# Gated expert feed-forward with layer norms around causal attention, per sequence

A Trainium2 kernel in raw Bass, and a series of changes to it. Each change is traced through the code, then its result is given.

The kernel pipelines NSEQ sequences: iteration i runs the first expert feed-forward ("A") of sequence i and the second ("B") of sequence i - 3, with the attention stages of the sequences between spread over the same iterations. `drive` emits three straight-line iterations, a register loop over pairs of iterations, and a straight-line tail up to i = NSEQ + 2, where stages whose sequence is not `live()` are skipped. The tensor engine does matmuls and transposes into PSUM; the scalar, vector and gpsimd engines copy, normalise and split operands into high and low parts; the sync engine issues the transfers. Buffers are shared by phase: `on`, the normalised attention output, is the same memory as `xn["A"]`. All ordering comes from counting semaphores, where `wait(eng, name, b, k)` targets b.n * per + k (plus b.reg * 2 * per in the register loop, and capped at NSEQ * per outside it), and from each engine's own instruction order.

## The inputs

The reference program's inputs, by name, type and shape:

~~~text
L0_attn_x: float32 [16, 512, 256]
L0_attn_Wq: float32 [256, 256]
L0_attn_Wkv: float32 [256, 512]
L0_attn_Wo: float32 [256, 256]
L0_ffn_gate_W: float32 [256, 4]
L0_ffn_gate_b: float32 [4]
L0_ffn_W1: float32 [4, 256, 256]
L0_ffn_b1: float32 [4, 256]
L0_ffn_g1: float32 [4, 256]
L0_ffn_be1: float32 [4, 256]
L0_ffn_W2: float32 [4, 256, 256]
L0_ffn_b2: float32 [4, 256]
L0_ffn_g2: float32 [4, 256]
L0_ffn_be2: float32 [4, 256]
~~~

## The kernel

This version passes the check below. Parts that the changes do not touch are left out, as marked.

~~~python
import concourse.bass as bass
from concourse import mybir
from contextlib import ExitStack
def macaron_kernel(nc, x, Wq, Wkv, Wo, gate_W, gate_b, W1, b1, g1, be1, W2, b2, g2, be2, out):
    fp32, fp32r, bf16 = mybir.dt.float32, mybir.dt.float32r, mybir.dt.bfloat16
    ALU, ACT, AX = mybir.AluOpType, mybir.ActivationFunctionType, mybir.AxisListType
    NSEQ, S, D = x.shape
    NEXP = gate_W.shape[1]
    P = 128
    H, HD = 16, D // 16
    T = S // P
    C = D // P
    HC = H // C
    QUAD = 4
    SCALE = float(HD) ** -0.5
    LN_EPS = 1e-5
    MASKED = -1e30
    NBLK = T * (T + 1) // 2
    WIDE = NBLK * P
    QPART = (0, 0, 0, 1, 1, 2)
    KPART = (0, 1, 2, 0, 1, 0)
    G = len(QPART)
    KR = G * HD
    MCOL = {3: 0, 2: 4 * P, 0: 7 * P, 1: 8 * P}
    ECOL = {0: 0, 1: 4 * P, 3: 7 * P, 2: 8 * P}
    ctx = ExitStack()
    with ctx:
        def sb(name, shape, dt=fp32):
            return ctx.enter_context(nc.sbuf_tensor(name, shape, dt))
        def ps(name, shape, dt=fp32):
            return ctx.enter_context(nc.psum_tensor(name, shape, dt))
        WKD = NEXP * C * D
# ... lines 33 to 51 left out
        xn = {k: sb(f"xn{k}", [P, T, D]) for k in "AB"}
        xn["Q"], on = xn["B"], xn["A"]
        xt = {k: [sb(f"xt{k}_{p}", [P, C, S], fp32r) for p in "hl"] for k in "AB"}
        xt["Q"], xt["O"] = xt["A"], xt["B"]
# ... lines 56 to 87 left out
        NPT = 5
        O_HF = T * D
        O_U = O_HF + C * S
        O_QK = O_U + T * D
        N_QK = 3 * C * S // 2
        O_R = O_QK + 2 * N_QK
# ... lines 94 to 111 left out
        per = {}
        sem = {}
        def mk(name, n):
            per[name] = n
            sem[name] = ctx.enter_context(nc.semaphore(name))
# ... lines 117 to 151 left out
        mk("keep", 16)
        mk("resid", 16)
        mk("qk", 2 * C)
        mk("p1", 2 * C)
        mk("r1", 2 * C)
        mk("p2", 2 * C)
        mk("p3", 2 * C)
        mk("v", 2)
        mk("va", 2)
        mk("spread", 16 * 2 * G * HC)
        mk("m", H)
        mk("bm", H)
        mk("nm", 1)
        mk("nsp", 3)
        mk("nr", 2)
        mk("nt", 1)
        mk("ntc", 1)
        mk("nd", 16 * 3)
        mk("s", H)
        mk("e", H)
        mk("o", QUAD)
        mk("oc", QUAD)
        mk("ott", QUAD)
        mk("rd", QUAD)
        mk("on", QUAD)
        mk("xtO", C)
        mk("xhO", C)
        mk("xlO", C)
        mk("w", 2)
        mk("x2", 1)
        for n in ("cld", "cpool", "cdve", "settled", "cmisc"):
            mk(n, 0)
        class Seq:
            def __init__(self, n, reg=None):
                self.n, self.reg = n, reg
                self.s = n % 2
            def __sub__(self, k):
                return Seq(self.n - k, self.reg)
            def live(self):
                return self.reg is not None or 0 <= self.n < NSEQ
        def wait(eng, name, b, k=None):
            n = per[name]
            k = n if k is None else k
            v = b.n * n + k
            if b.reg is None:
                v = min(v, NSEQ * n)
                if v > 0:
                    eng.wait_ge(sem[name], v)
            else:
                assert v >= 0
                eng.wait_ge(sem[name], b.reg * (2 * n) + v)
        def settled(eng):
            eng.sem_inc(sem["settled"], 1)
        def inc(ins, name):
            return ins.then_inc(sem[name], 16 if name in ("load", "store", "keep", "resid", "spread", "nd") else 1)
        def units(i):
            a, b = i, i - 3
            return [(k, q, e) for e in range(NEXP) for k, q in (("A", a), ("B", b)) if q.live()]
        st_a = qs[0][:, :, :].rearrange("p h s -> p (h s)").bitcast(fp32)
        st_c = qs[1][:, :, :].rearrange("p h s -> p (h s)").bitcast(fp32)
        SWO = C * 3 * D
        SG = SWO + C * D
        st_w1, st_w2 = st_a[:, 0:WKD], st_a[:, WKD:2 * WKD]
        st_qkv, st_wo, st_g = st_c[:, 0:SWO], st_c[:, SWO:SG], st_c[:, SG:SG + C * NEXP]
        BROW = (0, 32)
        st_b = [t_[r:r + 3, :, :].rearrange("p t n -> p (t n)") for r, t_ in zip(BROW, (acc["B"], xn["B"]))]
        rowsum = sb("rowsum", [P, 2, NEXP * C])
        bsum = sb("bsum", [64, 2, NEXP])
        bpart = qkp[0].rearrange("p a c s -> p a (c s)")
        def drive(eng, iteration):
            first = 3
            loops = (NSEQ - first) // 2 if NSEQ > first else 0
            for i in range(first):
                iteration(Seq(i))
            if loops:
                with eng.Fori(0, loops) as r:
                    for o in range(2):
                        iteration(Seq(first + o, r))
            for i in range(first + 2 * loops, NSEQ + 3):
                iteration(Seq(i))
        NLOAD = 8 + 6 + 2 * C + 2
        NPOOL = 9 + NEXP - 1 + 5 + 4
        NDVE = 2 * (6 + 3 * 2 + 2) + 10
        MISC_PER = 4
        block = ctx.enter_context(nc.Block())
        @block.sync
        def _(eng):
            n = [0]
            def cld(dst, src):
                n[0] += 1
                eng.dma_start(dst, src, allow_slow_non_contiguous=True).then_inc(sem["cld"], 16)
            cld(acc["A"][:, :, :], x[0, :, :].rearrange("(t p) d -> p t d", p=P))
            cld(st_w1.rearrange("p (a n) -> p a n", n=D), W1.rearrange("e (c p) n -> p (e c) n", p=P))
            cld(st_w2.rearrange("p (a n) -> p a n", n=D), W2.rearrange("e (c p) n -> p (e c) n", p=P))
            cld(st_qkv.rearrange("p (c n) -> p c n", c=C)[:, :, 0:D], Wq.rearrange("(c p) n -> p c n", p=P))
            cld(st_qkv.rearrange("p (c n) -> p c n", c=C)[:, :, D:3 * D], Wkv.rearrange("(c p) n -> p c n", p=P))
            cld(st_wo.rearrange("p (c n) -> p c n", c=C), Wo.rearrange("(c p) n -> p c n", p=P))
            cld(st_g.rearrange("p (c n) -> p c n", c=C), gate_W.rearrange("(c p) n -> p c n", p=P))
            cld(gb[:, :], gate_b.rearrange("(n o) -> n o", o=1))
            for m, b in enumerate((b1, b2)):
                for r in range(3):
                    cld(st_b[m][r:r + 1, :], b.rearrange("(o e) n -> o (e n)", o=1))
            for c in range(C):
                cld(g1c[:, :, c], g1[:, c * P:(c + 1) * P].rearrange("e p -> p e"))
                cld(be1c[:, :, c], be1[:, c * P:(c + 1) * P].rearrange("e p -> p e"))
            for dst, src in ((g2b, g2), (be2b, be2)):
                cld(dst[:, :, :].rearrange("p e n -> p (e n)"),
                    src.rearrange("(o e) n -> o (e n)", o=1).broadcast_to([P, NEXP * D]))
            assert n[0] == NLOAD, (n, NLOAD)
            def rows(t, b):
                v = t[b.n, :, :] if b.reg is None else \
                    t[bass.ds(b.reg * 2 + b.n, 1), :, :].rearrange("o s d -> (o s) d")
                return v.rearrange("(t p) d -> p t d", p=P)
            def iteration(i):
                b = i
                if b.live():
                    wait(eng, "accA", b)
                    settled(eng)
                    inc(eng.dma_start(rows(out, b), acc["A"][:, :, :]), "keep")
                b = i - 3
                if b.live():
                    wait(eng, "accB", b)
                    settled(eng)
                    inc(eng.dma_start(rows(out, b), acc["B"][:, :, :]), "store")
                b = Seq(i.n + 1, i.reg)
                if b.live():
                    wait(eng, "keep", i)
                    settled(eng)
                    wait(eng, "xnQ", i)
                    settled(eng)
                    inc(eng.dma_start(acc["A"][:, :, :], rows(x, b)), "load")
                b = i - 2
                if b.live():
                    wait(eng, "keep", b)
                    settled(eng)
                    wait(eng, "x2", b - 1)
                    settled(eng)
                    wait(eng, "o", b)
                    settled(eng)
                    inc(eng.dma_start(res[:, :, :], rows(out, b)), "resid")
                b = i - 1
                if b.live():
                    wait(eng, "ntc", b)
                    settled(eng)
                    for p in range(3):
                        inc(eng.dma_start(qs[b.s][KR + p:KR + p + 1, :, :], nmt[p * H:(p + 1) * H, :]), "nd")
                b = i
                if b.live():
                    wait(eng, "s", b - 2)
                    settled(eng)
                    for n_, (src, dst, parts) in enumerate(((qkp[0], qs, QPART), (qkp[1], ks, KPART))):
                        wait(eng, "p3", b, C * (n_ + 1))
                        settled(eng)
                        for hc in range(HC):
                            for g in range(G):
                                inc(eng.dma_start(dst[b.s][g * HD:(g + 1) * HD, hc::HC, :],
                                                  src[hc * HD:(hc + 1) * HD, parts[g], :, :]), "spread")
            drive(eng, iteration)
            wait(eng, "store", Seq(NSEQ - 1))
            wait(eng, "load", Seq(NSEQ - 2))
            wait(eng, "spread", Seq(NSEQ - 1))
        @block.gpsimd
        def _(eng):
            cp = [0]
            def step(ins):
                cp[0] += 1
                ins.then_inc(sem["cpool"], 1)
                eng.wait_ge(sem["cpool"], cp[0])
            step(eng.memset(identf[:, :], 0.0))
            step(eng.affine_select(out=identf[:, :], in_=identf[:, :], compare_op=ALU.not_equal, fill=1.0,
                                   base=0, pattern=[[-1, P]], channel_multiplier=1))
            step(eng.tensor_copy(identb[:, :], identf[:, :]))
            step(eng.memset(mask_q[:, :], 0.0))
            step(eng.affine_select(out=mask_q[:, :], in_=mask_q[:, :], compare_op=ALU.is_ge, fill=MASKED,
                                   base=0, pattern=[[-1, P]], channel_multiplier=1))
            step(eng.memset(mask_k[:, :], 0.0))
            step(eng.affine_select(out=mask_k[:, :], in_=mask_k[:, :], compare_op=ALU.is_ge, fill=MASKED,
                                   base=0, pattern=[[1, P]], channel_multiplier=-1))
            step(eng.memset(neghalf[:, :], -0.5))
            step(eng.memset(lower[:, :, :, :], 0.0))
            for e in range(NEXP):
                if e:
                    step(eng.memset(lower[:, :, e, 0:e], 1.0))
            for m, r in enumerate(BROW):
                step(eng.memset(ones3[m][:, :], 0.0))
                step(eng.memset(ones3[m][r:r + 3, :], 1.0))
            step(eng.memset(bias[:, :, :], 0.0))
            for s in range(2):
                step(eng.memset(ks[s][64:P, :, :], 1.0))
                step(eng.memset(va[s][:, :, :, HD:HD + 1], 1.0))
            assert cp[0] == NPOOL, (cp, NPOOL)
            def inv_std(src, tmp, dst, names, b, k, scale):
                settled(eng)
                inc(eng.tensor_scalar(tmp, src, scale, LN_EPS, ALU.mult, ALU.add), names[0])
                wait(eng, names[0], b, k)
                inc(eng.tensor_tensor(dst, tmp, neghalf[:, 0:T], ALU.pow), names[1])
            def ln(k, b):
                wait(eng, f"ln{k}", b)
                inv_std(mv[k][:, :, 1], rtmp[k][:, :], rstd[k][:, :], (f"lt{k}", f"lr{k}"), b, 1, 1.0)
            def iteration(i):
                us = units(i)
                for s in range(len(us) + 2):
                    if s < len(us):
                        k, b, e = us[s]
                        wait(eng, f"ysq{k}", b, e + 1)
                        wait(eng, f"n{k}", b, 2 * e)
                        inv_std(ss1[k][:, :], tmp1[k][:, :], rs1[k][:, :], (f"yt{k}", f"yrs{k}"), b, e + 1, 1.0 / D)
                    if s >= 2:
                        k, b, e = us[s - 2]
                        wait(eng, f"zsq{k}", b, e + 1)
                        if e == 0:
                            wait(eng, f"gd{k}", b)
                            wait(eng, f"init{k}", b)
                        inv_std(ss2[k][:, :], tmp2[k][:, :], rs2[k][:, :], (f"zt{k}", f"zrs{k}"), b, e + 1, 1.0 / D)
                        wait(eng, f"zrs{k}", b, e + 1)
                        wait(eng, f"u{k}", b, e)
                        inc(eng.tensor_tensor(wst[k][:, :], rs2[k][:, :], wgt[k][:, :, e], ALU.mult), f"za{k}")
                    if 1 <= s <= len(us):
                        k, b, e = us[s - 1]
                        for c in range(C):
                            wait(eng, f"hh{k}", b, 2 * e + c + 1)
                            inc(eng.tensor_tensor(hl[:, c, :], hf[:, c, :], hh[:, c, :].bitcast(fp32),
                                                  ALU.subtract), f"hl{k}")
# ... lines 375 to 396 left out
            def high(k, b, last=None):
                for c in range(C):
                    wait(eng, f"xt{k}", b, c + 1)
                    inc(eng.activation(xt[k][0][:, c, :], tps[:, c, :], ACT.Copy), f"xh{k}")
# ... lines 401 to 485 left out
            def o_copy(b, g):
                wait(eng, "o", b, g + 1)
                wait(eng, "ott", b, g)
                inc(eng.activation(ot[:, :], ops, ACT.Copy), "oc")
# ... lines 490 to 492 left out
        def _(eng):
            eng.wait_ge(sem["cld"], 16 * NLOAD)
            eng.wait_ge(sem["cpool"], NPOOL)
            cd = [0]
            def step(ins):
                cd[0] += 1
                ins.then_inc(sem["cdve"], 1)
                eng.wait_ge(sem["cdve"], cd[0])
            for m, (st, w) in enumerate(((st_w1, w1), (st_w2, w2))):
                v = st.rearrange("p (a n) -> p a n", n=D)
                step(eng.tensor_reduce(rowsum[:, m, :], v, AX.X, ALU.add))
                step(eng.tensor_scalar(rowsum[:, m, :], rowsum[:, m, :], -1.0 / D, None, ALU.mult))
                step(eng.tensor_tensor(v, v, rowsum[:, m, :].unsqueeze(2).broadcast_to([P, NEXP * C, D]), ALU.add))
                b = st_b[m].rearrange("p (a n) -> p a n", n=D)
                bs = bsum[BROW[m]:BROW[m] + 3, m, :]
                step(eng.tensor_reduce(bs, b, AX.X, ALU.add))
                step(eng.tensor_scalar(bs, bs, -1.0 / D, None, ALU.mult))
                step(eng.tensor_tensor(b, b, bs.unsqueeze(2).broadcast_to([3, NEXP, D]), ALU.add))
                r0 = BROW[m]
                dst = bias[r0:r0 + 3, :, :].rearrange("p e n -> p (e n)")
                bp = bpart[r0:r0 + 3, :, :]
                for r in range(3):
                    step(eng.tensor_copy(bp[:, r, :], st_b[m]))
                    if r < 2:
                        step(eng.tensor_tensor(st_b[m], st_b[m], bp[:, r, :], ALU.subtract))
                    if r == 0:
                        step(eng.tensor_scalar(dst, bp[:, 0, :], identf[r0:r0 + 3, r0:r0 + 1], None, ALU.mult))
                    else:
                        step(eng.scalar_tensor_tensor(out=dst, in0=bp[:, r, :], scalar=identf[r0:r0 + 3, r0 + r:r0 + r + 1], in1=dst,
                                                      op0=ALU.mult, op1=ALU.add))
            for st, w in ((st_w1, w1), (st_w2, w2), (st_qkv, wqkv), (st_wo, wo), (st_g, gw)):
                flat = [w_[:, :, :, :].rearrange("p e c n -> p (e c n)") if len(w_.shape) == 4 else
                        w_[:, :, :].rearrange("p c n -> p (c n)") for w_ in w]
                step(eng.tensor_copy(flat[0], st))
                step(eng.tensor_tensor(flat[1], st, flat[0].bitcast(fp32), ALU.subtract))
            assert cd[0] == NDVE, (cd, NDVE)
            def ln(k, b, src):
                for t in range(T):
                    ins = eng.bn_stats(out=st6[k][:, t, :], in_=src[:, t, :])
                inc(ins, f"lb{k}")
                wait(eng, f"lb{k}", b)
                settled(eng)
                for t in range(T):
                    ins = eng.bn_aggr(out=mv[k][:, t, :], in_=st6[k][:, t, :])
                inc(ins, f"ln{k}")
            def ln_out(k, b, src):
                wait(eng, f"lr{k}", b)
                for t in range(T):
                    ins = eng.tensor_scalar(xn[k][:, t, :], src[:, t, :], mv[k][:, t, 0:1], rstd[k][:, t:t + 1],
                                            ALU.subtract, ALU.mult)
                inc(ins, f"xn{k}")
            def low(k, b):
                for c in range(C):
                    wait(eng, f"xh{k}", b, c + 1)
                    inc(eng.tensor_tensor(xt[k][1][:, c, :], tps[:, c, :], xt[k][0][:, c, :].bitcast(fp32),
                                          ALU.subtract), f"xl{k}")
            def gate(i, k, b):
                n = [0]
                if (i - 1).live():
                    wait(eng, "p3", i - 1)
                def g(ins, w=True):
                    inc(ins, f"gd{k}")
                    n[0] += 1
                    if w:
                        wait(eng, f"gd{k}", b, n[0])
                wait(eng, f"g{k}", b)
                inc(eng.tensor_scalar(gt, tps[0:NEXP, 0, :], gb[:, 0:1], None, ALU.add), f"gt{k}")
                wait(eng, f"gtt{k}", b)
                g(eng.tensor_copy(gs[k][:, :, :], tps[:, 1, 0:T * NEXP].rearrange("p (t e) -> p t e", e=NEXP)))
                eng.tensor_reduce(gmax[k][:, :], gs[k][:, :, :], AX.X, ALU.max).then_inc(sem["cmisc"], 1)
                waitmisc(b)
                g(eng.tensor_tensor(gcmp[:, :, 0, :], gs[k][:, :, :],
# ... lines 565 to 573 left out
                g(eng.scalar_tensor_tensor(out=gexp[k][:, :, :], in0=grank[k][:, :, :], scalar=1.5,
                                           in1=gexp[k][:, :, :], op0=ALU.is_lt, op1=ALU.mult))
                eng.tensor_reduce(gsum[k][:, :], gexp[k][:, :, :], AX.X, ALU.add).then_inc(sem["cmisc"], 1)
                waitmisc(b)
                g(eng.reciprocal(gsum[k][:, :], gsum[k][:, :]))
# ... lines 579 to 583 left out
            def waitmisc(b):
                misc["n"] += 1
                v = misc["n"]
                if misc["reg"] is None:
                    eng.wait_ge(sem["cmisc"], v)
                else:
                    eng.wait_ge(sem["cmisc"], misc["reg"] * misc["per"] + v)
            def iteration(i):
                if i.reg is None and misc["reg"] is not None:
                    misc["n"] += misc["per"] * (misc["loops"] - 1)
                    misc["reg"] = None
                if i.reg is not None:
                    misc["reg"], misc["per"], misc["loops"] = i.reg, 2 * MISC_PER, (NSEQ - 3) // 2
                us = units(i)
                for k, b in (("A", i), ("B", i - 3)):
# ... lines 599 to 681 left out
                                                res[:, 2 * j:2 * j + 2, :], ALU.add)
                    inc(ins, "x2")
                    wait(eng, "x2", e_)
                    ln("B", e_, acc["B"])
                if nxt.live():
                    wait(eng, "load", i)
                    ln("A", nxt, acc["A"])
                if i.live():
                    for n_ in range(2 * C):
                        wait(eng, "p1", i, n_ + 1)
                        if n_:
                            wait(eng, "p3", i, n_)
                        inc(eng.tensor_tensor(qkr, bank[:, n_ % 4, :], qkp[n_ // C][:, 0, n_ % C, :],
                                              ALU.subtract), "r1")
                    for j in range(2):
                        wait(eng, "v", i, j + 1)
                        inc(eng.tensor_copy(va[i.s][:, 2 * j:2 * j + 2, :, 0:HD],
                                            bank[:, 6 + j, :].rearrange("p (t h d) -> p t h d", t=2, h=H)), "va")
                if e_.live():
                    if i.live():
                        wait(eng, "xtQ", i)
                    ln_out("B", e_, acc["B"])
                if nxt.live():
                    if e_.live():
                        wait(eng, "xtO", e_)
                    ln_out("A", nxt, acc["A"])
                    low("A", nxt)
                if e_.live():
                    low("B", e_)
            def normalise(b, g):
                if g == 0:
                    wait(eng, "xtO", b - 1)
                    if (b - (-2)).live():
                        wait(eng, "xtA", b - (-2))
                wait(eng, "ott", b, g + 1)
                v = rps.rearrange("p (t q d) -> p t q d", t=T, q=QUAD)
                inc(eng.reciprocal(rden[:, :, :], v[:, :, :, HD]), "rd")
                wait(eng, "rd", b, g + 1)
                inc(eng.tensor_tensor(on[:, :, g * QUAD * HD:(g + 1) * QUAD * HD].rearrange("p t (q d) -> p t q d", q=QUAD),
                                      v[:, :, :, 0:HD], rden[:, :, :].unsqueeze(3).broadcast_to([P, T, QUAD, HD]),
                                      ALU.mult), "on")
            ln("A", Seq(0), acc["A"])
            ln_out("A", Seq(0), acc["A"])
            low("A", Seq(0))
            drive(eng, iteration)
        @block.tensor
        def _(eng):
            eng.wait_ge(sem["cpool"], NPOOL)
            eng.wait_ge(sem["cdve"], NDVE)
            PROD = ((0, 0), (0, 1), (1, 0))
            def xpose(k, b):
                wait(eng, f"xn{k}", b)
                for c in range(C):
                    for t in range(T):
                        mm = eng.transpose(tps[:, c, t * P:(t + 1) * P], xn[k][:, t, c * P:(c + 1) * P], identf[:, :])
                    inc(mm, f"xt{k}")
            def tokens(out_, lhs, rhs, m=None, e=None):
                n = 0
                for c in range(C):
                    for a, w in PROD:
                        n += 1
                        mm = eng.matmul(out_, lhs(a, c), rhs(w, c), start=(n == 1),
                                        stop=(n == 3 * C and m is None))
                if m is not None:
                    mm = eng.matmul(out_, ones3[m][:, :], bias[:, e, :], start=False, stop=True)
                return mm
            def iteration(i):
                us = units(i)
                for k, b in (("A", i), ("B", i - 3)):
                    if not b.live():
                        continue
                    wait(eng, f"xl{k}", b)
                    free_t(i, k)
                    n = 0
                    for c in range(C):
                        for a, w in PROD:
                            n += 1
                            mm = eng.matmul(tps[0:NEXP, 0, :], gw[w][:, c, :], xt[k][a][:, c, :], start=(n == 1),
                                            stop=(n == 3 * C))
                    inc(mm, f"g{k}")
                    wait(eng, f"gt{k}", b)
                    settled(eng)
                    for t in range(T):
                        mm = eng.transpose(tps[:, 1, t * NEXP:(t + 1) * NEXP], gt[:, t * P:(t + 1) * P],
                                           identf[0:NEXP, 0:NEXP])
                    inc(mm, f"gtt{k}")
                    wait(eng, f"gd{k}", b, 1)
                for s in range(len(us) + 2):
                    if s < len(us):
                        k, b, e = us[s]
                        for t in range(T):
                            if t % 2 == 0 and e:
                                wait(eng, f"n{k}", b, 2 * (e - 1) + t // 2 + 1)
                            mm = tokens(yps[k][:, t // 2, (t % 2) * D:(t % 2 + 1) * D],
                                        lambda a, c: xt[k][a][:, c, t * P:(t + 1) * P],
                                        lambda w, c: w1[w][:, e, c, :], 0, e)
                            if t % 2:
                                inc(mm, f"y{k}")
                    if 1 <= s <= len(us):
                        k, b, e = us[s - 1]
                        wait(eng, f"n{k}", b, 2 * e + 2)
                        if s >= 2:
                            kk, bb, ee = us[s - 2]
                            wait(eng, f"hf{kk}", bb, 2 * ee + 2)
                        for c in range(C):
                            for t in range(T):
                                mm = eng.transpose(tps[:, c, t * P:(t + 1) * P], yn[:, t, c * P:(c + 1) * P],
                                                   identf[:, :])
                            inc(mm, f"t{k}")
                    if s >= 2:
                        k, b, e = us[s - 2]
                        wait(eng, f"hl{k}", b, 2 * e + 2)
# ... lines 794 to 816 left out
                            w_ = (t + 1) * P
                            eng.matmul(mps[:, o:o + w_], qs[m.s][0:KR, h, t * P:(t + 1) * P], ks[m.s][0:KR, h, 0:w_],
                                       start=True, stop=False)
                            mm = eng.matmul(mps[:, o + w_ - P:o + w_], identb[:, :], mask_q[:, :], start=False,
                                            stop=True)
                        inc(mm, "m")
                    if e_.live():
                        if h == 0:
                            wait(eng, "nd", e_)
                            wait(eng, "va", e_)
                        else:
                            wait(eng, "e", e_, h)
                        for j in (0, 1, 3, 2):
                            o = ECOL[j]
                            w_ = S - j * P
                            eng.matmul(eps_[:, o:o + w_], ks[e_.s][0:KR + 3, h, j * P:(j + 1) * P],
                                       qs[e_.s][0:KR + 3, h, j * P:S], start=True, stop=False)
                            mm = eng.matmul(eps_[:, o:o + P], identb[:, :], mask_k[:, :], start=False, stop=True)
                        inc(mm, "s")
                        if h % QUAD == 0 and h >= QUAD:
                            pv(e_, h // QUAD - 1)
                        if h % QUAD == 2 and h >= QUAD:
                            o_back(e_, h // QUAD - 1)
                if e_.live():
                    pv(e_, QUAD - 1)
                    o_back(e_, QUAD - 1)
                if m.live():
                    wait(eng, "nsp", m)
                    if e_.live():
                        wait(eng, "on", e_)
                    settled(eng)
                    r16 = rps.bitcast(bf16)
                    for t in range(T):
                        mm = eng.transpose(r16[0:3 * H, t * P:(t + 1) * P],
                                           nmp[:, t, :, :].rearrange("p a h -> p (a h)"), identb[:, :])
                    inc(mm, "nt")
                nxt = Seq(i.n + 1, i.reg)
                if e_.live():
                    wait(eng, "e", e_)
                    wait(eng, "on", e_)
                    for c in range(C):
                        for t in range(T):
                            mm = eng.transpose(tps[:, c, t * P:(t + 1) * P], on[:, t, c * P:(c + 1) * P], identf[:, :])
                        inc(mm, "xtO")
                if i.live():
                    if e_.live():
                        wait(eng, "xlO", e_)
                    xpose("Q", i)
                if m.live():
                    wait(eng, "ntc", m)
                if e_.live():
                    wait(eng, "xlO", e_)
                    wait(eng, "oc", e_)
                    for t in range(T):
                        mm = tokens(bank[:, 6 + t // 2, (t % 2) * D:(t % 2 + 1) * D],
                                    lambda a, c: xt["O"][a][:, c, t * P:(t + 1) * P], lambda w, c: wo[w][:, c, :])
                        if t % 2:
                            inc(mm, "w")
                if i.live():
                    wait(eng, "xlQ", i)
                    if m.live():
                        wait(eng, "bm", m)
                    for n_ in range(2 * C):
                        n = 0
                        for c in range(C):
                            for a, w in PROD:
                                n += 1
                                mm = eng.matmul(bank[:, n_, :], wqkv[w][:, c, n_ * P:(n_ + 1) * P],
                                                xt["Q"][a][:, c, :], start=(n == 1), stop=(n == 3 * C))
                        inc(mm, "qk")
# ... lines 887 to 903 left out
            def free_t(i, k):
                if k == "A":
                    if (i - 3).live():
                        wait(eng, "xlB", i - 3)
                elif i.live():
                    wait(eng, "gdA", i, 1)
            def pv(b, g):
                wait(eng, "e", b, (g + 1) * QUAD)
                if g:
                    wait(eng, "oc", b, g)
                for j in range(T):
                    for q in range(QUAD):
                        h = g * QUAD + q
                        mm = eng.matmul(ops[q * 32:q * 32 + HD + 1, j * P:S], va[b.s][:, j, h, :],
                                        pt[:, h % NPT, ECOL[j]:ECOL[j] + S - j * P],
                                        start=(j == 0), stop=(j == T - 1))
                inc(mm, "o")
            def o_back(b, g):
                wait(eng, "oc", b, g + 1)
                if g:
                    wait(eng, "on", b, g)
                for t in range(T):
                    mm = eng.transpose(rps[:, t * P:(t + 1) * P], ot[:, t * P:(t + 1) * P], identf[:, :])
                inc(mm, "ott")
            xpose("A", Seq(0))
            drive(eng, iteration)
_INS = ['L0_attn_x', 'L0_attn_Wq', 'L0_attn_Wkv', 'L0_attn_Wo', 'L0_ffn_gate_W', 'L0_ffn_gate_b', 'L0_ffn_W1',
        'L0_ffn_b1', 'L0_ffn_g1', 'L0_ffn_be1', 'L0_ffn_W2', 'L0_ffn_b2', 'L0_ffn_g2', 'L0_ffn_be2']
def kernel(**inputs):
# ... lines 933 to 938 left out
    for name in _INS:
        a = _np.ascontiguousarray(inputs[name])
        arrays[f"in_{name}_dram"] = a
        args.append(nc.dram_tensor(f"in_{name}_dram", a.shape, _mybir.dt.from_np(a.dtype), kind="ExternalInput").ap())
    shape = inputs['L0_attn_x'].shape
    args.append(nc.dram_tensor("out_0_dram", shape, _mybir.dt.float32, kind="ExternalOutput").ap())
# ... lines 945 to 948 left out
~~~

## The check

Each version is built for the chip and then run in the instruction-level simulator with its race detector on. The run must end, and the outputs must be finite and agree with the reference within bounds. A version can fail by a data race (a PSUM bank conflict among them), a semaphore race, a deadlock, NaN or inf, wrong values, a read of memory that it has not written, or a refusal by the build. The simulator fills memory that was never written with NaN and refuses most reads of bytes that still belong to an earlier tile.

## Change 1, to the kernel above

~~~diff
--- before.py
+++ after.py
@@ -179,7 +179,7 @@
         mk("xlO", C)
         mk("w", 2)
         mk("x2", 1)
-        for n in ("cld", "cpool", "cdve", "settled", "cmisc"):
+        for n in ("cld", "cpool", "cdve", "cact", "cmisc"):
             mk(n, 0)
         class Seq:
             def __init__(self, n, reg=None):
@@ -200,8 +200,6 @@
             else:
                 assert v >= 0
                 eng.wait_ge(sem[name], b.reg * (2 * n) + v)
-        def settled(eng):
-            eng.sem_inc(sem["settled"], 1)
         def inc(ins, name):
             return ins.then_inc(sem[name], 16 if name in ("load", "store", "keep", "resid", "spread", "nd") else 1)
         def units(i):
@@ -266,42 +264,32 @@
                 b = i
                 if b.live():
                     wait(eng, "accA", b)
-                    settled(eng)
                     inc(eng.dma_start(rows(out, b), acc["A"][:, :, :]), "keep")
                 b = i - 3
                 if b.live():
                     wait(eng, "accB", b)
-                    settled(eng)
                     inc(eng.dma_start(rows(out, b), acc["B"][:, :, :]), "store")
                 b = Seq(i.n + 1, i.reg)
                 if b.live():
                     wait(eng, "keep", i)
-                    settled(eng)
                     wait(eng, "xnQ", i)
-                    settled(eng)
                     inc(eng.dma_start(acc["A"][:, :, :], rows(x, b)), "load")
                 b = i - 2
                 if b.live():
                     wait(eng, "keep", b)
-                    settled(eng)
                     wait(eng, "x2", b - 1)
-                    settled(eng)
                     wait(eng, "o", b)
-                    settled(eng)
                     inc(eng.dma_start(res[:, :, :], rows(out, b)), "resid")
                 b = i - 1
                 if b.live():
                     wait(eng, "ntc", b)
-                    settled(eng)
                     for p in range(3):
                         inc(eng.dma_start(qs[b.s][KR + p:KR + p + 1, :, :], nmt[p * H:(p + 1) * H, :]), "nd")
                 b = i
                 if b.live():
                     wait(eng, "s", b - 2)
-                    settled(eng)
                     for n_, (src, dst, parts) in enumerate(((qkp[0], qs, QPART), (qkp[1], ks, KPART))):
                         wait(eng, "p3", b, C * (n_ + 1))
-                        settled(eng)
                         for hc in range(HC):
                             for g in range(G):
                                 inc(eng.dma_start(dst[b.s][g * HD:(g + 1) * HD, hc::HC, :],
@@ -341,7 +329,6 @@
                 step(eng.memset(va[s][:, :, :, HD:HD + 1], 1.0))
             assert cp[0] == NPOOL, (cp, NPOOL)
             def inv_std(src, tmp, dst, names, b, k, scale):
-                settled(eng)
                 inc(eng.tensor_scalar(tmp, src, scale, LN_EPS, ALU.mult, ALU.add), names[0])
                 wait(eng, names[0], b, k)
                 inc(eng.tensor_tensor(dst, tmp, neghalf[:, 0:T], ALU.pow), names[1])
@@ -531,7 +518,6 @@
                     ins = eng.bn_stats(out=st6[k][:, t, :], in_=src[:, t, :])
                 inc(ins, f"lb{k}")
                 wait(eng, f"lb{k}", b)
-                settled(eng)
                 for t in range(T):
                     ins = eng.bn_aggr(out=mv[k][:, t, :], in_=st6[k][:, t, :])
                 inc(ins, f"ln{k}")
@@ -709,10 +695,6 @@
                 if e_.live():
                     low("B", e_)
             def normalise(b, g):
-                if g == 0:
-                    wait(eng, "xtO", b - 1)
-                    if (b - (-2)).live():
-                        wait(eng, "xtA", b - (-2))
                 wait(eng, "ott", b, g + 1)
                 v = rps.rearrange("p (t q d) -> p t q d", t=T, q=QUAD)
                 inc(eng.reciprocal(rden[:, :, :], v[:, :, :, HD]), "rd")
@@ -760,7 +742,6 @@
                                             stop=(n == 3 * C))
                     inc(mm, f"g{k}")
                     wait(eng, f"gt{k}", b)
-                    settled(eng)
                     for t in range(T):
                         mm = eng.transpose(tps[:, 1, t * NEXP:(t + 1) * NEXP], gt[:, t * P:(t + 1) * P],
                                            identf[0:NEXP, 0:NEXP])
@@ -844,7 +825,6 @@
                     wait(eng, "nsp", m)
                     if e_.live():
                         wait(eng, "on", e_)
-                    settled(eng)
                     r16 = rps.bitcast(bf16)
                     for t in range(T):
                         mm = eng.transpose(r16[0:3 * H, t * P:(t + 1) * P],
~~~

The change drops the settled helper with its calls, renames that semaphore entry to cact, and removes the xtO and xtA waits from normalise. Two things are to be checked: whether normalise writes on, which is xn["A"], only after the tensor engine's xtO and xtA transposes have read it, and whether each instruction that followed a settled call is still ordered by the waits that remain.

`normalise(b, g)` now opens with `wait(eng, "ott", b, g + 1)`, a count raised by the last transpose of `o_back(b, g)`. The `xtO` transposes of b - 1 sit in the previous iteration of the same tensor queue. For sequence i = b + 2, that queue's iteration starts with `wait(eng, f"xl{k}", b)` for A; `low` waits `xhA` and `high` waits `xtA`, per c, so all `xtA` transposes of i are done before `o_back(b, 0)`. The Trainium skill ("TensorE: Matmul & The Clock Gate") has matmuls start and complete in program order, so the `ott` count covers both sets of reads.

`settled` was one `eng.sem_inc`, which waits for nothing. The sync engine's ten calls stood behind waits on `accA`, `accB`, `keep`, `xnQ`, `x2`, `o`, `ntc`, `s` and `p3`, and each wait still precedes its `dma_start`. In `inv_std` the callers' waits and `wait(eng, names[0], b, k)` remain. `bn_aggr` still follows `lb`, the `gt` transposes `gt`, the `nmp` transposes `nsp` and `on`. All fourteen sites keep their producers ordered.

Verdict: it passes the check.

Result: the version passed the check.

## Change 2, on top of change 1

~~~diff
--- before.py
+++ after.py
@@ -695,6 +695,10 @@
                 if e_.live():
                     low("B", e_)
             def normalise(b, g):
+                if g == 0:
+                    wait(eng, "xtO", b - 1)
+                    if (b - (-2)).live():
+                        wait(eng, "xtA", b - (-2))
                 wait(eng, "ott", b, g + 1)
                 v = rps.rearrange("p (t q d) -> p t q d", t=T, q=QUAD)
                 inc(eng.reciprocal(rden[:, :, :], v[:, :, :, HD]), "rd")
@@ -833,7 +837,6 @@
                 nxt = Seq(i.n + 1, i.reg)
                 if e_.live():
                     wait(eng, "e", e_)
-                    wait(eng, "on", e_)
                     for c in range(C):
                         for t in range(T):
                             mm = eng.transpose(tps[:, c, t * P:(t + 1) * P], on[:, t, c * P:(c + 1) * P], identf[:, :])
~~~

The change puts the xtO and xtA waits back into normalise and removes the tensor engine's wait on the on semaphore directly before the xtO transposes. Two things are to be checked: whether the xtO transposes read on only after normalise's last write in every iteration where e_ is live, and whether the tensor engine reaches the awaited xtO and xtA counts without depending on that normalise.

Before the `xtO` transposes the tensor engine now has only `wait(eng, "e", e_)`. The other full wait on `on` sits inside `if m.live():`, ahead of the `nmp` transposes. The sync engine handles `ntc` for i - 1 and `o` for i - 2, matching `m` and `e_`, and the tail of `drive` includes i = NSEQ + 1. There `e_` is NSEQ - 1, live, while `m` is NSEQ, not live, so that block is skipped. `o_back(e_, 3)` has waited only for three of the four `on` counts, and `pv(e_, 3)` has already seen all 16 of `e`. The transposes therefore start right after `o_back`. `normalise(e_, 3)` starts only on that `o_back`'s `ott`, then writes columns 12 * HD to 16 * HD of `on`, while the transposes with c = C - 1 read them. Nothing orders the two.

The restored waits name `xtO` of b - 1 and `xtA` of b + 2, both issued before `o_back(b, 0)`, so they are reached without this `normalise`. They say nothing about `xtO` of the same b, and the race on `xn["A"]` stands.

Verdict: it fails with a data race.

Result: the version failed with a data race.

~~~text
RaceCondition: Single-core race (core 0)
WRITE(xnA) without proper synchronization with prior op READ(xnA) which is PE instruction #15315, but this WRITE is only synchronized with PE instructions through #15310.
Prior Instruction I-12957 :  PE Matmult out=[dt.float32@bank_set+2560:[[4096, 128], [1, 128]]] in=[dt.float32@identf_set:[[128, 128], [1, 128]], dt.float32@xnA_set+128:[[1024, 128], [1, 128]]] start_tensor_calc=True stop_tensor_calc=True is_transpose=True tile_size=(128, 128) tile_position=(0, 0) 
Current Instruction I-6324 : DVE TensorTensor wait:S[rd]>=64 out=[dt.float32@xnA_set+192:[[1024, 128], [256, 4], [1, 64]]] in=[dt.float32@bank_set+3584:[[4096, 128], [32, 16], [1, 16]], dt.float32@rden_set:[[16, 128], [1, 16], [0, 16]]] op=AluOpType.mult  update:S[on]++1
~~~

## Change 3, to the kernel above

~~~diff
--- before.py
+++ after.py
@@ -844,7 +844,6 @@
                     wait(eng, "nsp", m)
                     if e_.live():
                         wait(eng, "on", e_)
-                    settled(eng)
                     r16 = rps.bitcast(bf16)
                     for t in range(T):
                         mm = eng.transpose(r16[0:3 * H, t * P:(t + 1) * P],
@@ -853,7 +852,6 @@
                 nxt = Seq(i.n + 1, i.reg)
                 if e_.live():
                     wait(eng, "e", e_)
-                    wait(eng, "on", e_)
                     for c in range(C):
                         for t in range(T):
                             mm = eng.transpose(tps[:, c, t * P:(t + 1) * P], on[:, t, c * P:(c + 1) * P], identf[:, :])
~~~

The change removes the settled call before the nmp transposes and the wait on the on semaphore directly before the xtO transposes. Two things are to be checked: whether the nmp transposes into rps are still ordered after nsp and after normalise's reads of rps, and whether the xtO transposes follow normalise's last write of on in every iteration where e_ is live.

The `nmp` transposes keep `wait(eng, "nsp", m)` and, when `e_` is live, `wait(eng, "on", e_)`, which asks for all four counts of `e_`. Each count is raised by the multiply in `normalise` that reads `rps`, after its `reciprocal` was awaited through `rd`. The removed `settled` was a bare increment, so writing `r16`, which is `rps`, stays ordered.

That `on` wait exists only under `if m.live():`. By the sync engine's indices (`ntc` at i - 1, `o` at i - 2), `m` is one sequence ahead of `e_`. At i = NSEQ + 1, which the tail of `drive` runs, `e_` = NSEQ - 1 is live and `m` = NSEQ is not. The tensor engine then goes from `o_back(e_, 3)`, which waited for three `on` counts, past `wait(eng, "e", e_)`, already met by `pv(e_, 3)`, into the `xtO` transposes. Meanwhile `normalise(e_, 3)`, released by the `ott` of that `o_back`, writes `on` columns 12 * HD to 16 * HD. The transposes with c = C - 1 read these columns with nothing between: a race on `xn["A"]`.

Verdict: it fails with a data race.

Result: the version failed with a data race.

~~~text
RaceCondition: Single-core race (core 0)
WRITE(xnA) without proper synchronization with prior op READ(xnA) which is PE instruction #15315, but this WRITE is only synchronized with PE instructions through #15310.
Prior Instruction I-13164 :  PE Matmult out=[dt.float32@bank_set+2560:[[4096, 128], [1, 128]]] in=[dt.float32@identf_set:[[128, 128], [1, 128]], dt.float32@xnA_set+128:[[1024, 128], [1, 128]]] start_tensor_calc=True stop_tensor_calc=True is_transpose=True tile_size=(128, 128) tile_position=(0, 0) 
Current Instruction I-6519 : DVE TensorTensor wait:S[rd]>=64 out=[dt.float32@xnA_set+192:[[1024, 128], [256, 4], [1, 64]]] in=[dt.float32@bank_set+3584:[[4096, 128], [32, 16], [1, 16]], dt.float32@rden_set:[[16, 128], [1, 16], [0, 16]]] op=AluOpType.mult  update:S[on]++1
~~~

## Change 4, to the kernel above

~~~diff
--- before.py
+++ after.py
@@ -709,10 +709,6 @@
                 if e_.live():
                     low("B", e_)
             def normalise(b, g):
-                if g == 0:
-                    wait(eng, "xtO", b - 1)
-                    if (b - (-2)).live():
-                        wait(eng, "xtA", b - (-2))
                 wait(eng, "ott", b, g + 1)
                 v = rps.rearrange("p (t q d) -> p t q d", t=T, q=QUAD)
                 inc(eng.reciprocal(rden[:, :, :], v[:, :, :, HD]), "rd")
@@ -760,7 +756,6 @@
                                             stop=(n == 3 * C))
                     inc(mm, f"g{k}")
                     wait(eng, f"gt{k}", b)
-                    settled(eng)
                     for t in range(T):
                         mm = eng.transpose(tps[:, 1, t * NEXP:(t + 1) * NEXP], gt[:, t * P:(t + 1) * P],
                                            identf[0:NEXP, 0:NEXP])
~~~

The change removes the xtO and xtA waits from normalise and the settled call between the gt wait and the gtt transposes. Two things are to be checked: whether normalise overwrites on, which is xn["A"], only after the earlier xtO and xtA transposes have read it, and whether the gtt transposes read gt only after the vector engine has written it.

The write of `on` in `normalise(b, g)` comes after `wait(eng, "ott", b, g + 1)`, target 4 * b + g + 1, raised by the last transpose of `o_back(b, g)`. The earlier readers sit on the same tensor queue. `xtO` of b - 1 belongs to the iteration before. `xtA` of b + 2 is complete when the tensor engine passes `wait(eng, f"xl{k}", b)` for A at the head of iteration b + 2, because `low` waits `xhA` and `high` waits `xtA` for each c. `o_back(b, 0)` follows in that iteration. Matmuls complete in program order, as the Trainium skill states on its TensorE page, so `ott` implies that both sets of reads are over.

For `gt`, the vector engine's `tensor_scalar` into `gt` itself carries the `gt{k}` increment, so the count rises when the write completes. The tensor engine's `wait(eng, f"gt{k}", b)` now stands directly before the loop of T transposes that read `gt`. The removed call was one `sem_inc`, which held nothing back, so the read still follows the write.

Verdict: it passes the check.

Result: the version passed the check.
